# A change to a kernel

A Trainium2 kernel in raw Bass. Each change is traced through the code before it is run; then its result is given, and at the end why.

## The inputs

From the reference program:

~~~python
kernel_name = 'mk_pixart_seq_d4_seqx_r4_1579e8'
~~~

The reference program's inputs, by name, type and shape:

~~~text
x: float32 [2, 1024, 256]
cond_1024: float32 [2, 256]
ctx_1024: float32 [2, 77, 256]
mask_BxS2_bf1: bool [2, 77]
mask_SxS_bk0: bool [1024, 1024]
L0_xcond_w_ada: float32 [256, 2304]
L0_xcond_b_ada: float32 [2304]
L0_xcond_w_qkv: float32 [256, 768]
L0_xcond_b_qkv: float32 [768]
L0_xcond_w_so: float32 [256, 256]
L0_xcond_b_so: float32 [256]
L0_xcond_w_q: float32 [256, 256]
L0_xcond_b_q: float32 [256]
L0_xcond_w_kv: float32 [256, 512]
L0_xcond_b_kv: float32 [512]
L0_xcond_w_co: float32 [256, 256]
L0_xcond_b_co: float32 [256]
L0_xcond_w_m1: float32 [256, 2048]
L0_xcond_b_m1: float32 [2048]
L0_xcond_w_m2: float32 [1024, 256]
L0_xcond_b_m2: float32 [256]
L1_xcond_ln_gamma: float32 [256]
L1_xcond_ln_beta: float32 [256]
L1_xcond_Wq: float32 [256, 256]
L1_xcond_Wk: float32 [256, 256]
L1_xcond_Wv: float32 [256, 256]
L1_xcond_router_W: float32 [768, 3]
L1_xcond_router_b: float32 [3]
L1_xcond_e_w1: float32 [3, 768, 512]
L1_xcond_e_b1: float32 [3, 512]
L1_xcond_e_w2: float32 [3, 512, 256]
L1_xcond_e_b2: float32 [3, 256]
L1_xcond_gate_w1: float32 [768, 256]
L1_xcond_gate_b1: float32 [256]
L1_xcond_gate_w2: float32 [256, 256]
L1_xcond_gate_b2: float32 [256]
L1_xcond_out_w: float32 [256, 256]
L1_xcond_out_b: float32 [256]
L2_xcond_adaLN_W: float32 [256, 2304]
L2_xcond_adaLN_b: float32 [2304]
L2_xcond_norm1_w: float32 [256]
L2_xcond_qkv_W: float32 [256, 768]
L2_xcond_attn_out_W: float32 [256, 256]
L2_xcond_normc_w: float32 [256]
L2_xcond_cq_W: float32 [256, 256]
L2_xcond_ck_W: float32 [256, 256]
L2_xcond_cv_W: float32 [256, 256]
L2_xcond_co_W: float32 [256, 256]
L2_xcond_norm2_w: float32 [256]
L2_xcond_mlp_W1: float32 [256, 1024]
L2_xcond_mlp_b1: float32 [1024]
L2_xcond_mlp_W2: float32 [1024, 256]
L2_xcond_mlp_b2: float32 [256]
L3_xcond_W_mod: float32 [256, 1536]
L3_xcond_b_mod: float32 [1536]
L3_xcond_W_qkv: float32 [256, 768]
L3_xcond_b_qkv: float32 [768]
L3_xcond_W_proj: float32 [256, 256]
L3_xcond_b_proj: float32 [256]
L3_xcond_W_qc: float32 [256, 256]
L3_xcond_b_qc: float32 [256]
L3_xcond_W_kvc: float32 [256, 512]
L3_xcond_b_kvc: float32 [512]
L3_xcond_W_cproj: float32 [256, 256]
L3_xcond_b_cproj: float32 [256]
L3_xcond_W_mlp1: float32 [256, 1024]
L3_xcond_b_mlp1: float32 [1024]
L3_xcond_W_mlp2: float32 [1024, 256]
L3_xcond_b_mlp2: float32 [256]
~~~

## The kernel

This version passes the check below. Parts that the changes do not touch are left out, as marked.

~~~python
from contextlib import ExitStack
import numpy as np
import concourse.bass as bass
from concourse import mybir
F32 = mybir.dt.float32
BF16 = mybir.dt.bfloat16
U8 = mybir.dt.uint8
I32 = mybir.dt.int32
ALU = mybir.AluOpType
ACT = mybir.ActivationFunctionType
AX_X = mybir.AxisListType.X
P = 128
# ... lines 13 to 20 left out
LC = 77
# ... lines 22 to 27 left out
TPB = BLK // P
# ... lines 29 to 39 left out
TAKEN = -3.0e38
# ... lines 41 to 59 left out
class Count:
    def __init__(self, sem, step=1):
        self.sem, self.step, self.value, self.at, self.final = sem, step, 0, {}, False
    def tick(self, key):
        self.value += self.step
        assert not self.final or self.at[key] == self.value, (self.sem.name, key)
        self.at[key] = self.value
        return self.sem, self.step
    def also(self, key, of):
        self.at[key] = self.at[of]
# ... lines 70 to 72 left out
    def latest(self):
# ... lines 74 to 78 left out
        self.ap, self.left = ap, free
# ... lines 80 to 84 left out
        self.aps, self.left, self.at, self.final = aps, [()] * len(aps), {}, False
    def take(self, i, key, *left):
        slot = Slot(self.aps[i], self.left[i])
        self.left[i] = left
        self.at[key] = slot
        return slot
# ... lines 91 to 93 left out
        self.left, self.final = [()] * len(self.aps), True
class Mute:
    def then_inc(self, *args):
        return self
    def wait_ge(self, *args):
        return self
# ... lines 100 to 107 left out
    def wait_ge(self, sem, value):
        assert value > 0
        if self.met.get(sem.name, 0) < value:
            self.met[sem.name] = value
            self.e.wait_ge(sem, value)
# ... lines 113 to 115 left out
class Stage:
    beats = 1
# ... lines 118 to 123 left out
    def pool(self, po):
        return iter(())
# ... lines 126 to 131 left out
    for program, n in parts:
# ... lines 133 to 148 left out
def build_program(nc, a, out):
    with ExitStack() as ctx:
# ... lines 151 to 180 left out
        s_left = slots([r[:, 0:8 * LC].rearrange("p (a i n) -> p a i n", a=2, i=4) for r in topk_room])
        s_exp = slots([r[:, 8 * LC:12 * LC].rearrange("p (i n) -> p i n", i=4) for r in topk_room])
        top8 = slots([sb(f"top{i}", [P, 4, 3, 8]) for i in range(2)])
# ... lines 184 to 232 left out
        dense, turned = count("dense"), count("turned")
        probs, evac = count("probs"), count("evac")
        maxima, vec = count("maxima"), count("vec")
        pool_done = count("pool_done")
# ... lines 237 to 296 left out
        class Start(Stage):
# ... lines 298 to 309 left out
            def vector(self, ve):
# ... lines 311 to 315 left out
                ve.e.tensor_scalar(scondT[:, :, :], scondT[:, :, :], 0.5, 0.5, ALU.mult, ALU.add).then_inc(*vec.tick("sigmoid"))
                ve.wait_ge(*vec["sigmoid"])
                ve.e.tensor_tensor(scondT[:, :, :], scondT[:, :, :], condT[:, :, :], ALU.mult).then_inc(*vec.tick("silu"))
                for i, name in ((0, "L0_b_qkv"), (2, "L0_b_q"), (4, "L3_b_qkv"), (6, "L3_b_qc")):
                    c = COLS[name]
                    ve.e.tensor_scalar(bq[:, i:i + 2], cols[:, c:c + 2], 0.25, None, ALU.mult).then_inc(*vec.tick(("bq", i)))
                ve.e.tensor_scalar(half_cols[:, :], cols[:, :], 0.5, None, ALU.mult).then_inc(*vec.tick("half"))
                yield
            def scalar(self, ac):
                ac.wait_ge(*ld_cond["all"])
                ac.e.activation(scondT[:, :, :], condT[:, :, :], ACT.Tanh, scale=0.5).then_inc(*evac.tick("tanh_cond"))
                yield
            def pool(self, po):
                for i, (q, k) in enumerate(((q_buf[0], k_buf[0]), (q_buf[1], k_buf[1]), (window_q, window_k))):
                    if i:
                        po.wait_ge(*pool_done.latest)
                    po.e.memset(k[BIAS_ROW:STACK, :, :], -1.0).then_inc(*pool_done.tick(("k_rows", i, 0)))
                    po.wait_ge(*pool_done["k_rows", i, 0])
                    po.wait_ge(*pool_done.latest)
                    po.e.memset(k[BIAS_ROW:BIAS_ROW + 1, :, :], 0.0).then_inc(*pool_done.tick(("k_rows", i)))
                    po.wait_ge(*pool_done.latest)
                    po.e.memset(q[BIAS_ROW:BIAS_ROW + 1, :, :], 1.0).then_inc(*pool_done.tick(("q_rows", i)))
                po.wait_ge(*pool_done.latest)
                po.e.memset(V[:, :, :, D:DV], 1.0).then_inc(*pool_done.tick("V_ones"))
                po.wait_ge(*pool_done.latest)
                po.e.memset(V_high[:, :, :, D:DV], 1.0).then_inc(*pool_done.tick("V_high_ones"))
                for b in range(B):
                    po.wait_ge(*pool_done.latest)
                    po.e.memset(Vx[b][:, :, D:DV], 1.0).then_inc(*pool_done.tick(("Vx_ones", b)))
                    po.wait_ge(*pool_done.latest)
                    po.e.memset(kx_stack[b][BIAS_ROW:STACK, :, :], -1.0).then_inc(*pool_done.tick(("kx_rows", b, 0)))
                    po.wait_ge(*pool_done["kx_rows", b, 0])
                    po.wait_ge(*pool_done.latest)
                    po.e.memset(kx_stack[b][BIAS_ROW:BIAS_ROW + 1, :, :], 0.0).then_inc(*pool_done.tick(("kx_rows", b)))
                yield
# ... lines 351 to 357 left out
        class Mods(Stage):
# ... lines 359 to 443 left out
            def finish(self, ve, p, lo, hi):
                if self.name == "anchor":
                    if p == len(self.pieces) - 1:
                        ve.wait_ge(*vec[self.name, "copy", p])
                        ve.e.tensor_scalar(half_anchor[:, :, :], anchor1[:, :, :], 0.5, None, ALU.mult).then_inc(
                            *vec.tick("half_anchor"))
                    return
                for i, (_, sc) in enumerate(NORMS[self.name]):
# ... lines 452 to 458 left out
                    if self.name == "L2":
                        ve.wait_ge(*vec[self.name, "plus", i])
                        for c in range(CC):
                            col = COLS[("L2_n1", "L2_nc", "L2_n2")[i]] + c
                            ve.e.tensor_scalar(m[:, sc + c, :], m[:, sc + c, :], cols[:, col:col + 1], None, ALU.mult).then_inc(
# ... lines 464 to 474 left out
        def newton_step(ve, key, y, v, w, n):
            ve.e.tensor_tensor(w, y, y, ALU.mult).then_inc(*vec.tick((key, "root", n)))
            ve.wait_ge(*vec[key, "root", n])
            ve.e.scalar_tensor_tensor(out=w, in0=w, scalar=-0.5, in1=v, op0=ALU.mult, op1=ALU.mult).then_inc(
                *vec.tick((key, "root", n + 1)))
            ve.wait_ge(*vec[key, "root", n + 1])
            ve.e.scalar_tensor_tensor(out=y, in0=w, scalar=1.5, in1=y, op0=ALU.add, op1=ALU.mult).then_inc(
                *vec.tick((key, "root", n + 2)))
        def inverse_root(ve, key, y, room, var, eps):
# ... lines 484 to 489 left out
            ve.e.tensor_scalar(y.bitcast(I32), w.bitcast(I32), -1, ROOT_GUESS, ALU.mult, ALU.add).then_inc(
# ... lines 491 to 501 left out
        class Norm(Stage):
# ... lines 503 to 511 left out
            def vector(self, ve):
# ... lines 513 to 526 left out
                for t in self.tiles:
# ... lines 528 to 530 left out
                    ve.e.tensor_scalar(z.ap[:, 0:C], x[b][:, t, :], mv[b][:, t, 0:1], rstd[b][:, t:t + 1],
                                       ALU.subtract, ALU.mult).then_inc(*vec.tick((key, "z", t)))
# ... lines 533 to 555 left out
            def scalar(self, ac):
# ... lines 557 to 562 left out
                for t in self.tiles:
                    bl, i = divmod(t, TPB)
                    if i == TPB - 1:
                        ac.wait_ge(*turned[key, t])
                        for c in range(CC):
# ... lines 568 to 570 left out
                            for src, to, at, n in runs:
                                m = ac.e.activation(hT[b][:, to, c, at:at + n], banks[key, bl, c].ap[:, src:src + n], ACT.Identity,
                                                    scale=self.scale(c), bias=self.shift(c))
# ... lines 574 to 577 left out
        class Parts(Stage):
# ... lines 579 to 610 left out
            def scalar(self, ac):
# ... lines 612 to 614 left out
                for n, (c, bl) in enumerate(self.items):
# ... lines 616 to 620 left out
                    ac.e.activation(t.ap[:, :], banks[k].ap[:, :], ACT.Identity, scale=self.scale, bias=self.bias(c)).then_inc(
# ... lines 622 to 628 left out
            def pool(self, po):
                yield from rest(2 * self.pace)
                for c, bl in self.items:
                    if self.rope:
                        k = (self.key, c, bl)
                        t = work[k, "t"].ap[:, :]
                        po.wait_ge(*ld_rope["all"])
                        po.wait_ge(*vec[k, "shuffled"])
                        po.wait_ge(*pool_done.latest)
                        po.e.tensor_tensor(t, t, cosT, ALU.mult).then_inc(*pool_done.tick((k, "cos")))
                    yield from rest(2 * self.pace)
# ... lines 640 to 648 left out
            def split(self, ve, c, bl):
                k = (self.key, c, bl)
                t, p = work[k, "t"].ap[:, :], part_slots[k]
                if self.rope:
# ... lines 653 to 659 left out
                    ve.e.tensor_tensor(r.ap[:, :], r.ap[:, :], sinT, ALU.mult).then_inc(*vec.tick((k, "sin")))
# ... lines 661 to 745 left out
        class Attending(Stage):
# ... lines 747 to 750 left out
            def group(self, beat, lag, n):
                g, i = divmod(beat - self.lead - lag, self.period)
                return (g, i) if 0 <= g < self.groups and i < n else None
# ... lines 754 to 776 left out
            def finish_copy(self, ac, g):
# ... lines 778 to 781 left out
                ac.e.activation(f_slot.ap[:, :], banks[self.key, "pv", g].ap[:, :], ACT.Copy).then_inc(*evac.tick((self.key, "sum", g)))
# ... lines 783 to 789 left out
            def finish_out(self, ve, g):
# ... lines 791 to 800 left out
                for half in blocks_of(self.blk):
                    a0 = half * PAIR if self.blk is None else 0
                    ve.e.tensor_tensor(
                        o_view[self.b][:, half * TPB:(half + 1) * TPB, at:at + n * D].rearrange("p t (h d) -> p t h d", d=D),
                        v4[:, :, a0:a0 + n, 0:D], d.ap[:, :, a0:a0 + n].unsqueeze(3).to_broadcast([P, TPB, n, D]), ALU.mult).then_inc(
                        *vec.tick((self.key, "out", g, half)))
                    vec.also((self.key, "out", g), (self.key, "out", g, half))
        class Attention(Attending):
# ... lines 809 to 849 left out
            def sync(self, sp):
                for g in range(self.depth):
                    self.load(sp, g)
                for beat in range(self.beats):
                    if now := self.group(beat, self.rows_at + 2, 1):
# ... lines 855 to 863 left out
                    if now := self.group(beat, self.exp_at + self.n, 1):
# ... lines 865 to 867 left out
            def tensor(self, pe):
                turns = 0
                for beat in range(self.beats):
                    if now := self.group(beat, 0, self.n):
                        self.max_tile(pe, *now, turns)
                        turns += 1
                    if now := self.group(beat, self.rows_at + 1, 1):
# ... lines 875 to 882 left out
                    if now := self.group(beat, self.exp_at, self.n):
                        self.exp_tile(pe, *now)
                    if now := self.group(beat, self.pv_at, self.n):
                        if now[1] % 4 == 0:
                            self.pv(pe, now[0], now[1] // 4)
                    if now := self.group(beat, self.fin_at + self.late, 1):
                        g = now[0]
                        bank = banks.take(self.bank("max", turns), (self.key, "turn", g), (vec, (self.key, "out", g)))
# ... lines 891 to 893 left out
            def max_tile(self, pe, g, i, turn):
                bank = banks.take(self.bank("max", turn), (self.key, "max", g, i), (maxima, (self.key, g, i)))
# ... lines 896 to 914 left out
            def exp_tile(self, pe, g, i):
# ... lines 916 to 918 left out
                bank = banks.take(self.bank("exp", n), (self.key, "exp", g, i), (probs, (self.key, g, i)))
# ... lines 920 to 936 left out
            def pv(self, pe, g, kt):
# ... lines 938 to 946 left out
                for i in range(4 * kt, 4 * kt + 4):
# ... lines 948 to 950 left out
                    pe.wait_ge(*probs[self.key, g, i])
# ... lines 952 to 961 left out
            def scalar(self, ac):
                for beat in range(self.beats):
                    if now := self.group(beat, self.exp_at, self.n):
# ... lines 965 to 969 left out
                        ac.e.activation(p.ap[0:self.nk, :], banks[self.key, "exp", g, i].ap[0:self.nk, :], ACT.Exp).then_inc(
                            *probs.tick((self.key, g, i)))
                    if now := self.group(beat, self.fin_at, 1):
                        self.finish_copy(ac, now[0])
                    yield
            def vector(self, ve):
                for beat in range(self.beats):
                    if now := self.group(beat, self.fin_at + self.late + 1, 1):
                        self.finish_out(ve, now[0])
                    if now := self.group(beat, self.rows_at + 2, 1):
# ... lines 980 to 988 left out
                    if now := self.group(beat, 0, self.n):
                        self.max_of(ve, *now)
                    if now := self.group(beat, self.rows_at, 1):
# ... lines 992 to 1034 left out
        class TopK(Attending):
            lead, period, depth, lane, blk = 5, 16, 2, lane_a, None
            max_banks, exp_banks, pv_banks = (0, 1), (2, 3), (4,)
            def __init__(self, units, stacks_free):
                self.units, self.stacks_free = units, stacks_free
                self.groups = sum(u.groups for u in units)
                self.beats = self.lead + self.period * self.groups + 11
            def at(self, g):
                return self.units[g // 4], g % 4
# ... lines 1044 to 1048 left out
            def sync(self, sp):
                for g in range(self.depth):
                    self.load(sp, g)
                for beat in range(self.beats):
                    if now := self.group(beat, 14, 1):
# ... lines 1054 to 1056 left out
            def tensor(self, pe):
                turns = 0
                for beat in range(self.beats):
                    if now := self.group(beat, 0, 16):
                        if now[1] % 4 == 0:
                            self.scores(pe, *self.at(now[0]), now[1] // 4)
                    if now := self.group(beat, 7, 16):
                        if now[1] % 4 == 0:
                            self.turn(pe, *self.at(now[0]), now[1] // 4, turns)
                            turns += 1
                    if now := self.group(beat, 20, 1):
                        self.pv(pe, *self.at(now[0]))
                    if now := self.group(beat, 22, 1):
                        u, g = self.at(now[0])
                        bank = banks.take(self.bank("exp", turns), (u.key, "turn", g), (vec, (u.key, "out", g)))
                        u.finish_turn(pe, g, bank)
                        turns += 1
                    yield
# ... lines 1075 to 1081 stand in the diff
                pe.wait_ge(*ld_q[g % 2][u.key, g])
                for done, key in u.keys_ready:
                    pe.wait_ge(*done[key])
                q = of_four(q_stacks[u.key, g].ap)
                for i in range(TPB):
                    m = pe.e.matmul(bank.ap[:, i * LC:(i + 1) * LC], q[0:ROWS, n, i * P:(i + 1) * P],
                                    kx_stack[u.b][0:ROWS, g * u.heads + n, :], start=True, stop=True)
                m.then_inc(*max_scores.tick(k))
            def turn(self, pe, u, g, n, turns):
                k = (u.key, g, n)
                bank = banks.take(self.bank("exp", turns), (k, "turn"), (probs, (k, "turned")))
# ... lines 1093 to 1099 stand in the diff
            def pv(self, pe, u, g):
                bank = banks.take(4, (u.key, "pv", g), (evac, (u.key, "sum", g)))
                work.take(self.lane.work[6], (u.key, "sum", g), (turned, (u.key, "sum", g)))
                for f in bank.free:
                    pe.wait_ge(*f)
                for done, key in u.v_ready:
                    pe.wait_ge(*done[key])
                for n in range(4):
                    k = (u.key, g, n)
                    pe.wait_ge(*probs[k, "turned"])
# ... lines 1110 to 1112 left out
            def scalar(self, ac):
                for done, key in self.stacks_free:
                    ac.wait_ge(*done[key])
                for beat in range(self.beats):
                    if now := self.group(beat, 2, 16):
                        if now[1] % 4 == 0:
                            u, g = self.at(now[0])
# ... lines 1120 to 1126 stand in the diff
                    if now := self.group(beat, 7, 16):
                        if now[1] % 4 == 0:
                            u, g = self.at(now[0])
                            k = (u.key, g, now[1] // 4)
                            for f in work[k, "prob"].free:
                                ac.wait_ge(*f)
                            ac.wait_ge(*turned[k])
                            ac.e.activation(work[k, "prob"].ap[0:LC, :], banks[k, "turn"].ap[0:LC, :], ACT.Copy).then_inc(
                                *probs.tick((k, "turned")))
                    if now := self.group(beat, 21, 1):
# ... lines 1137 to 1139 left out
            def vector(self, ve):
                for done, key in self.stacks_free:
                    ve.wait_ge(*done[key])
                for beat in range(self.beats):
                    if now := self.group(beat, 1, 16):
                        u, g = self.at(now[0])
                        self.keep_16(ve, (u.key, g, now[1] // 4), now[1] // 4, now[1] % 4)
                    if now := self.group(beat, 23, 1):
# ... lines 1148 to 1153 stand in the diff
                if step == 0:
                    top = top8.take(n % 2, k, (probs, (k, TPB - 1)))
                    for f in top.free:
                        ve.wait_ge(*f)
# ... lines 1158 to 1165 stand in the diff
                        ve.e.max(top8[k].ap[:, i, 1, :], left[:, 0, i, :]).then_inc(*vec.tick((k, "top", 1, i)))
                else:
                    turn = step // 2
                    for f in s_left[k].free:
                        ve.wait_ge(*f)
                    for i in range(TPB):
                        ve.wait_ge(*vec[k, "top", turn, i])
# ... lines 1173 to 1184 stand in the diff
                for done, key in self.row_free:
                    sp.wait_ge(*done[key])
                if self.gate is not None:
                    n, at = self.gate
                    sp.wait_ge(*st_mod[n])
                    sp.e.dma_start(tmc[r][:, 0, :], rows_dram[n][b, at:at + C].partition_broadcast(P)).then_inc(
# ... lines 1191 to 1195 left out
            def pre_add(self, po):
# ... lines 1197 to 1200 left out
                if self.gate is not None:
                    po.wait_ge(*pool_done.latest)
                    po.e.tensor_tensor(tmc[r][:, 1, :], tmc[r][:, 1, :], tmc[r][:, 0, :], ALU.mult).then_inc(
                        *pool_done.tick((self.key, "row")))
                    po.wait_ge(*pool_done[self.key, "row"])
                for t in self.tiles:
                    po.wait_ge(*vec[self.norm.key, "z", t])
                    po.wait_ge(*pool_done.latest)
# ... lines 1209 to 1212 left out
            def rows_left(self):
                left = []
                if self.gate is not None:
                    left.append((vec, (self.key, "y", self.tiles[-1] - 1)))
                if self.bias is not None:
                    left.append((pool_done, (self.key, "pre", self.tiles[-1])))
                return left
            def add_vector(self, ve, tp, bank, y):
# ... lines 1221 to 1231 left out
                ve.e.tensor_tensor(y.ap[:, :].rearrange("p (t f) -> p t f", t=2), src, tmc[r][:, 0:1, :].to_broadcast([P, 2, C]),
                                   ALU.mult).then_inc(*vec.tick((self.key, "y", tp)))
            def add_pool(self, po, tp, y):
# ... lines 1235 to 1240 left out
                po.wait_ge(*pool_done.latest)
# ... lines 1242 to 1249 left out
        class OutProject(Adding):
            def __init__(self, lane, b, name, wname, attn, norm, gate, bias, row_free, roll=False, blk=None, r=None):
# ... lines 1252 to 1254 left out
                if roll:
                    self.steps = [("turn", bl, c) for bl in range(NB) for c in range(CC)]
                    self.steps += [("pair", tp, i) for tp in range(0, NT, 2) for i in range(2)]
                else:
                    self.steps = []
                    for bl in blocks_of(blk):
                        self.steps += [("turn", bl, c) for c in range(CC)]
                        self.steps += [("pair", bl * TPB + tp, i) for tp in range(0, TPB, 2) for i in range(2)]
                self.beats = len(self.steps) + 2
            def pool(self, po):
                self.pre_add(po)
                yield
                for what, tp, i in self.steps:
                    yield
                    if what == "pair" and i == 1 and self.gate is not None:
                        self.add_pool(po, tp, work[self.key, "y", tp])
            def tensor(self, pe):
# ... lines 1272 to 1274 left out
                for what, at, i in self.steps:
                    if what == "turn":
# ... lines 1277 to 1311 left out
            def scalar(self, ac):
                for what, bl, c in self.steps:
                    if what == "turn":
# ... lines 1315 to 1319 left out
                        for to, src, at, n in runs:
                            for f in work[self.key, to, c].free:
                                ac.wait_ge(*f)
                            m = ac.e.activation(work[self.key, to, c].ap[:, at:at + n], banks[k].ap[:, src:src + n], ACT.Copy)
# ... lines 1324 to 1331 left out
        class Mlp(Adding):
            def __init__(self, lane, b, name, norm, gated_unit, gate, bias, row_free, blk=None, r=None):
# ... lines 1334 to 1341 left out
                self.beats = (len(self.blocks) * self.nj + 1) * self.per + 3
            def at(self, beat):
                n, i = divmod(beat, self.per)
                return (self.blocks[n // self.nj], n % self.nj, i) if 0 <= n < len(self.blocks) * self.nj else (0, 0, None)
# ... lines 1346 to 1348 left out
            def pool(self, po):
                self.pre_add(po)
                for beat in range(self.beats):
                    bl, j, i = self.at(beat - self.per)
                    if j == self.nj - 1 and i == self.per - 1:
                        for tp in (bl * TPB, bl * TPB + 2):
                            self.add_pool(po, tp, work[self.key, "y", tp])
                    yield
            def tensor(self, pe):
# ... lines 1358 to 1361 left out
                for beat in range(self.beats):
# ... lines 1363 to 1404 left out
            def scalar(self, ac):
                for beat in range(self.beats):
                    bl, j, i = self.at(beat)
                    key = (self.key, bl, j, 0)
                    if i == 1:
# ... lines 1410 to 1415 left out
                        if self.gated_unit:
                            ac.e.activation(act.ap[:, :], banks[key].ap[:, :], ACT.Tanh, scale=0.5, bias=half).then_inc(
# ... lines 1418 to 1423 left out
                        ac.e.activation(hid.ap[:, :], banks[key].ap[:, :], ACT.Identity, scale=0.5, bias=half).then_inc(
                            *evac.tick((key, "half")))
                    if i == 3 and not self.gated_unit:
                        act = work[key, "act"].ap[:, :]
                        ac.wait_ge(*vec[key, "cubic"])
                        ac.e.activation(act, act, ACT.Tanh, scale=float(2 * 0.044715 * np.sqrt(2 / np.pi))).then_inc(
                            *evac.tick((key, "tanh")))
                    yield
            def vector(self, ve):
                for beat in range(self.beats):
                    bl, j, i = self.at(beat)
                    if i == 2:
                        key = (self.key, bl, j, 0)
                        act, hid = work[key, "act"].ap[:, :], work[key, "hid"].ap[:, :]
                        if self.gated_unit:
                            ve.wait_ge(*evac[key, "half"])
                            ve.e.scalar_tensor_tensor(out=hid, in0=act, scalar=1.0, in1=hid, op0=ALU.add, op1=ALU.mult).then_inc(
                                *vec.tick((key, "silu")))
                        else:
                            ve.wait_ge(*evac[key, "half"])
                            ve.e.scalar_tensor_tensor(out=act, in0=act, scalar=1 / 0.044715, in1=hid, op0=ALU.add, op1=ALU.mult).then_inc(
                                *vec.tick((key, "cubic")))
                    if i == 5 and self.gated_unit:
# ... lines 1447 to 1450 left out
                        ve.e.scalar_tensor_tensor(out=hid, in0=banks[key].ap[:, :], scalar=cols[:, self.c1 + 8 + j:self.c1 + 9 + j],
                                                  in1=hid, op0=ALU.add, op1=ALU.mult).then_inc(*vec.tick((key, "hid")))
                    bl, j, i = self.at(beat - self.per)
                    if i == 0 and not self.gated_unit:
# ... lines 1455 to 1457 left out
                        ve.e.scalar_tensor_tensor(out=hid, in0=act, scalar=1.0, in1=hid, op0=ALU.add, op1=ALU.mult).then_inc(
# ... lines 1459 to 1464 left out
        class Context(Stage):
# ... lines 1466 to 1510 left out
            def scalar(self, ac):
                for c in range(CC):
# ... lines 1513 to 1520 left out
                    for dst, event in ((t.ap[:, 0:B * LC], "t"), (p.ap[:, 0, 0:B * LC], "p0")):
                        ac.e.activation(dst, banks[k].ap[:, 0:B * LC], ACT.Identity, scale=1.0, bias=bias).then_inc(
                            *evac.tick((k, event)))
                    yield
            def vector(self, ve):
                n = B * LC
                for b in range(B):
                    if self.masked:
                        ve.wait_ge(*ld_const["all"])
                        ve.e.tensor_scalar(kx_row[b][:, :], key_u8[:, b, :], 1.0, -MASKED, ALU.subtract, ALU.mult).then_inc(
# ... lines 1531 to 1555 left out
            def pool(self, po):
                if self.rows_pool:
                    for b in range(B):
                        for done, key in self.kx_free[b]:
                            po.wait_ge(*done[key])
                        po.wait_ge(*pool_done.latest)
                        po.e.memset(kx_stack[b][BIAS_ROW:BIAS_ROW + 1, :, :], 0.0).then_inc(*pool_done.tick((self.key, "rows", b)))
                yield
# ... lines 1564 to 1599 left out
        class ContextNorm(Stage):
            beats = 3
# ... lines 1602 to 1626 left out
            def vector(self, ve):
                yield
                for b in range(B):
# ... lines 1630 to 1639 left out
                    ve.e.tensor_scalar(z, z, cst[b][:, 6:7], cst[b][:, 9:10], ALU.subtract, ALU.mult).then_inc(*vec.tick((k, "z")))
                yield
            def scalar(self, ac):
# ... lines 1643 to 1646 left out
                for b in range(B):
                    ac.wait_ge(*turned["ctx_norm", b])
                    ac.e.activation(ctxT[:, :, b, :], banks["ctx_norm", b].ap[:, 0:CC * LC].rearrange("p (c l) -> p c l", c=CC),
                                    ACT.Copy).then_inc(*evac.tick(("ctx_norm", b)))
                yield
        class Mask(Stage):
            beats = 10
# ... lines 1654 to 1664 left out
            def vector(self, ve):
                yield
                ve.wait_ge(*ld_mask["mask"])
                for i in range(NT):
                    yield
                    ve.e.tensor_scalar(mask_bias[:, i, :], mask_u8[:, i, :], 1.0, -MASKED, ALU.subtract, ALU.mult).then_inc(
# ... lines 1671 to 1673 left out
        class QueryRows(Stage):
            def __init__(self, after):
                self.after = after
            def pool(self, po):
                for done, key in self.after:
                    po.wait_ge(*done[key])
                for i in range(2):
                    po.wait_ge(*pool_done.latest)
                    po.e.memset(xq_stacks.aps[i][BIAS_ROW:BIAS_ROW + 1, :, :], 1.0).then_inc(*pool_done.tick(("xq_rows", i)))
                yield
        class KeyRows(Stage):
            def __init__(self, name, keys, queries, after):
                self.name, self.keys, self.queries, self.after = name, keys, queries, after
            def pool(self, po):
                for done, key in self.after:
                    po.wait_ge(*done[key])
                for i, k in enumerate(self.keys):
                    po.wait_ge(*pool_done.latest)
                    po.e.memset(k[BIAS_ROW:STACK, :, :], -1.0).then_inc(*pool_done.tick((self.name, i, 0)))
                    po.wait_ge(*pool_done[self.name, i, 0])
                    po.wait_ge(*pool_done.latest)
                    po.e.memset(k[BIAS_ROW:BIAS_ROW + 1, :, :], 0.0).then_inc(*pool_done.tick((self.name, i, 1)))
                    pool_done.also((self.name, i), (self.name, i, 1))
                for i, q in enumerate(self.queries):
                    po.wait_ge(*pool_done.latest)
                    po.e.memset(q[BIAS_ROW:BIAS_ROW + 1, :, :], 1.0).then_inc(*pool_done.tick((self.name, i, 2)))
                    pool_done.also((self.name, i), (self.name, i, 2))
                yield
        class Ones(Stage):
            def __init__(self, name, v, after):
                self.name, self.v, self.after = name, v, after
            def pool(self, po):
                for done, key in self.after:
                    po.wait_ge(*done[key])
                po.wait_ge(*pool_done.latest)
                po.e.memset(self.v[:, :, :, D:DV], 1.0).then_inc(*pool_done.tick(self.name))
                yield
        class Prototypes(Stage):
            beats = 13
# ... lines 1713 to 1723 left out
            def tensor(self, pe):
# ... lines 1725 to 1754 left out
                turn = 1
# ... lines 1756 to 1765 left out
            def scalar(self, ac):
                n = B * LC
                yield
                for i, (key, done, width) in enumerate((("wq", turned, CC * C), ("k", dense, CC * n), ("v", dense, CC * n))):
# ... lines 1770 to 1772 left out
                    ac.e.activation(self.room(i)[:, 0:width], banks["proto", key].ap[:, 0:width], ACT.Copy).then_inc(
# ... lines 1774 to 1776 left out
                ac.e.activation(wq_k1.rearrange("p c b l -> p (c b l)"), banks["proto", "scores"].ap[:, 0:CC * n], ACT.Copy).then_inc(
                    *evac.tick(("proto", "scores")))
                for name, width in self.wide:
                    yield
                    ac.wait_ge(*dense["proto", name])
                    for b in range(B):
                        ac.e.activation(wt[name][0:LC, CC + b, :], banks["proto", (name, b)].ap[0:LC, 0:width], ACT.Copy).then_inc(
# ... lines 1784 to 1786 left out
        class Experts(Adding):
# ... lines 1788 to 1819 left out
            def tensor(self, pe):
# ... lines 1821 to 1887 left out
                for n in range(E * self.nj + 1):
                    ex, j = divmod(n, self.nj)
# ... lines 1890 to 1953 left out
            def down(self, pe, ex, j, pair):
                key = self.key
                if j == 0:
# ... lines 1957 to 1959 left out
                    pe.wait_ge(*ld_w[f"L1w2_{ex}"][f"L1w2_{ex}"])
                pe.wait_ge(*vec[(key, ex, j), "hid"])
# ... lines 1962 to 1966 left out
                if pair:
                    m.then_inc(*dense.tick(((key, ex, j), "down")))
                else:
                    m.then_inc(*dense.tick(((key, ex, j), "down", 0)))
            def silu_scalar(self, ac, k2, col):
# ... lines 1972 to 1977 left out
                ac.e.activation(act.ap[:, :], banks[k2].ap[:, :], ACT.Tanh, scale=0.5, bias=bias).then_inc(*evac.tick((k2, "act")))
                for f in hid.free:
                    ac.wait_ge(*f)
                ac.e.activation(hid.ap[:, :], banks[k2].ap[:, :], ACT.Identity, scale=0.5, bias=bias).then_inc(*evac.tick((k2, "half")))
            def silu_vector(self, ve, k2):
                act, hid = work[k2, "act"].ap[:, :], work[k2, "hid"].ap[:, :]
                ve.wait_ge(*evac[k2, "half"])
                ve.e.scalar_tensor_tensor(out=hid, in0=act, scalar=1.0, in1=hid, op0=ALU.add, op1=ALU.mult).then_inc(*vec.tick((k2, "hid")))
            def scalar(self, ac):
# ... lines 1987 to 1991 left out
                ac.e.activation(w4, w4, ACT.Exp, scale=float(C) ** -0.5).then_inc(*evac.tick((key, "w", "exp")))
# ... lines 1993 to 1998 left out
                ac.e.activation(wT.ap[0:LC, :], banks[key, "w"].ap[0:LC, :], ACT.Copy).then_inc(*evac.tick((key, "w")))
# ... lines 2000 to 2010 left out
                ac.e.activation(prow[:, :, :], prow[:, :, :], ACT.Exp, scale=1.0).then_inc(*evac.tick((key, "p", "exp")))
# ... lines 2012 to 2017 left out
                ac.e.activation(pT.ap[0:E, :], banks[key, "p"].ap[0:E, :], ACT.Copy).then_inc(*evac.tick((key, "p")))
# ... lines 2019 to 2021 left out
                for tp in range(0, TPB, 2):
                    ac.wait_ge(*dense[key, "bias", tp])
                    ac.e.activation(routed[:, tp:tp + 2, :], banks[key, ("bias", tp)].ap[:, :].rearrange("p (t f) -> p t f", t=2),
                                    ACT.Copy).then_inc(*evac.tick((key, "bias", tp)))
                yield
                for n in range(E * self.nj + 1):
                    yield from rest(2)
                    if n < E * self.nj:
                        ex, j = divmod(n, self.nj)
# ... lines 2031 to 2037 left out
                for c in range(CC):
# ... lines 2039 to 2042 left out
                    ac.e.activation(rT.ap[:, :], banks[key, "rT", c].ap[:, :], ACT.Copy).then_inc(*evac.tick((key, "rT", c)))
                    yield
                for tp in range(0, TPB, 2):
# ... lines 2046 to 2049 left out
                    ac.e.activation(y, y, ACT.Tanh, scale=0.5).then_inc(*evac.tick((key, "y", tp)))
                    yield
                    yield
            def softmax(self, ve, what, src, dst, n, mx, sm):
# ... lines 2054 to 2063 left out
                ve.e.tensor_tensor(dst, dst, sm.unsqueeze(2).to_broadcast([P, TPB, n]), ALU.mult).then_inc(*vec.tick((key, what, "soft")))
            def vector(self, ve):
# ... lines 2066 to 2081 left out
                for n in range(E * self.nj + 1):
                    ex, j = divmod(n, self.nj)
                    yield from rest(3)
                    if n < E * self.nj:
                        self.silu_vector(ve, (key, ex, j))
                    yield
                    if n and j == 0:
                        for i in range(TPB):
                            if i == 0:
                                ve.wait_ge(*dense[(key, ex - 1, self.nj - 1), "down", 0])
                            if i == 2:
                                ve.wait_ge(*dense[(key, ex - 1, self.nj - 1), "down"])
                            if ex == 1:
                                ve.wait_ge(*evac[key, "bias", 2])
                            else:
                                ve.wait_ge(*vec[key, "routed", ex - 2, i])
                            ve.e.scalar_tensor_tensor(
                                out=routed[:, i, :], in0=banks[key, "acc", ex - 1, i // 2].ap[:, (i % 2) * C:(i % 2 + 1) * C],
                                scalar=prow[:, i, ex - 1:ex], in1=routed[:, i, :], op0=ALU.mult, op1=ALU.add).then_inc(
                                *vec.tick((key, "routed", ex - 1, i)))
# ... lines 2102 to 2109 left out
                for tp in range(0, TPB, 2):
# ... lines 2111 to 2126 left out
                    ve.e.tensor_scalar(y, y, 0.5, 0.5, ALU.mult, ALU.add).then_inc(*vec.tick((key, "sigmoid", tp)))
                    ve.wait_ge(*vec[key, "sigmoid", tp])
                    ve.wait_ge(*vec[key, "o", tp, "b"])
                    ve.e.tensor_tensor(y, r, y, ALU.mult).then_inc(*vec.tick((key, "out", tp)))
            def pool(self, po):
                yield from rest(self.beats - 1)
                for tp in range(0, TPB, 2):
                    t = self.bl * TPB + tp
                    po.wait_ge(*vec[self.norm.key, "z", t + 1])
                    po.wait_ge(*vec[self.key, "out", tp])
                    xt = x[self.b][:, t:t + 2, :]
                    po.wait_ge(*pool_done.latest)
                    po.e.tensor_tensor(xt, xt, work[self.key, "y", tp].ap[:, :].rearrange("p (t f) -> p t f", t=2), ALU.add).then_inc(
                        *pool_done.tick((self.key, "x", t)))
                yield
# ... lines 2142 to 2201 left out
        prototypes, before = Prototypes(lane_d), None
        last_win = [(exp_scores, (S_[1]["win"].key, 7, 3))]
        for b in range(B):
            st, rows = S_[b], S_[b]["rows"]
            in_lane = (lane_d, lane_a)[b]
            for bl in range(NB):
                top = st["topk", bl] = TopKBlock(b, bl, st["xq"], context0, [(dense, (st["xq"].key, 1, bl))])
                co = st["co", bl] = OutProject(in_lane, b, "L0co", "L0co", top, st["n2"], ("L0", 5 * C), a["L0_b_co"], rows, blk=bl)
# ... lines 2210 to 2304 left out
        load_l2so = Load(["L2so"], (dense, (two_["so"].key, NT - 2)))
        load_l2q = Load(["L2q"], (dense, (two_["xq"].key, 1, 1)))
        load_l2kv = Load(["L2k", "L2v"], (dense, (context0.key, "v", B - 1)))
        load_l2co = Load(["L2co"], (dense, (two_["co", 1].key, NT - 2)))
        after_l1 = [(dense, (two_["e", 1].key, "o", 2)), (dense, (two_["e", 1].key, "g", 2)), (dense, (two_["e", 1].key, "all"))]
        load_l2m = Load(["L2m1", "L2m2"], *after_l1)
        load_l3 = Load(["L3qkv", "L3so", "L3q", "L3kv", "L3co"], *after_l1)
# ... lines 2312 to 2318 stand in the diff
        third = KeyRows("third", [third_k], [third_q], [(exp_scores, (two_["self2"].key, 7, 31)), (maxima, (two_["self2"].key, 7, 31))])
        query_rows = QueryRows([(vec, ((two_["q2"].key, 1, 1), "sum"))])
        v_high2 = Ones("V_high_ones2", V_high, after_l1)
        v_late = Ones("V_late_ones", V_late, [(dense, (two_["co2"].key, NT - 2))])
        phases = [
            ([], [Start(mods["L0"])]),
# ... lines 2325 to 2331 left out
            ([topk_rest], of(0, ("co", 0), ("n3", 0), ("mlp", 0)) + [prototypes]
             + of(0, ("e", 0, "n"), ("e", 0)) + [early(0, ("co", 1))] + of(0, ("co", 1), ("n3", 1), ("mlp", 1)),
             [Rest(1), load_l1, load_l1m, Rest(3 * (load_l1.beats + load_l1m.beats))]),
# ... lines 2335 to 2346 left out
        def tensor_program(pe):
            for lanes in phases:
                weave(*[[(s.tensor(pe), s.beats) for s in lane] for lane in lanes])
        def vector_program(ve):
            for lanes in phases:
                weave(*[[(s.vector(ve), s.beats) for s in lane] for lane in lanes])
        def scalar_program(ac):
            for lanes in phases:
                weave(*[[(s.scalar(ac), s.beats) for s in lane] for lane in lanes])
        def pool_program(po):
            for lanes in phases:
                weave(*[[(s.pool(po), s.beats) for s in lane] for lane in lanes])
        def sync_program(sp):
            for lanes in phases:
                weave(*[[(s.sync(sp), s.beats) for s in lane] for lane in lanes])
# ... lines 2362 to 2406 left out
~~~

## The check

Each version is built for the chip and then run in the instruction-level simulator with its race detector on. The run must end, and the outputs must be finite and agree with the reference within bounds. A version can fail by a data race, a semaphore race, a deadlock, NaN or inf, wrong values, a read of memory that it has not written, or a refusal by the build. The simulator fills memory that was never written with NaN and refuses most reads of bytes that still belong to an earlier tile.

## Change 1, to the kernel above

~~~diff
--- before.py
+++ after.py
@@ -1075,7 +1075,7 @@
             def scores(self, pe, u, g, n):
                 k = (u.key, g, n)
                 bank = banks.take(self.bank("max", n), k, (probs, (k, TPB - 1)), (vec, (k, "left", 0, TPB - 1)))
-                s_left.take(n % 2, k, (vec, (k, "kept")))
+                s_left.take(n % 2, k, (pool_done, (k, "kept")))
                 s_exp.take(n % 2, k, (turned, k))
                 for f in bank.free:
                     pe.wait_ge(*f)
@@ -1093,7 +1093,7 @@
                 work.take(self.lane.work[(g * 4 + n) % 6], (k, "prob"), (pv_sums, k))
                 for f in bank.free:
                     pe.wait_ge(*f)
-                pe.wait_ge(*vec[k, "kept"])
+                pe.wait_ge(*pool_done[k, "kept"])
                 for i in range(TPB):
                     m = pe.e.transpose(bank.ap[0:LC, i * P:(i + 1) * P], s_exp[k].ap[:, i, :], ident[:, :])
                 m.then_inc(*turned.tick(k))
@@ -1120,7 +1120,10 @@
                             k = (u.key, g, now[1] // 4)
                             for f in s_exp[k].free:
                                 ac.wait_ge(*f)
-                            ac.wait_ge(*vec[k, "left", 0, TPB - 1])
+                            ac.wait_ge(*vec[k, "top", 0, TPB - 1])
+                            ac.e.activation(top8[k].ap[:, :, 2, 0:1], top8[k].ap[:, :, 0, 0:1], ACT.Copy, scale=-1.0).then_inc(
+                                *probs.tick((k, "low")))
+                            ac.wait_ge(*probs[k, "low"])
                             for i in range(TPB):
                                 ac.e.activation(s_exp[k].ap[:, i, :], banks[k].ap[:, i * LC:(i + 1) * LC], ACT.Exp,
                                                 bias=top8[k].ap[:, i, 2, 0:1]).then_inc(*probs.tick((k, i)))
@@ -1148,6 +1151,19 @@
                         u, g = self.at(now[0])
                         u.finish_out(ve, g)
                     yield
+            def pool(self, po):
+                for beat in range(self.beats):
+                    if now := self.group(beat, 5, 16):
+                        if now[1] % 4 == 0:
+                            u, g = self.at(now[0])
+                            k = (u.key, g, now[1] // 4)
+                            left, ex = s_left[k].ap, s_exp[k].ap
+                            po.wait_ge(*probs[k, TPB - 1])
+                            po.wait_ge(*vec[k, "left", 1, TPB - 1])
+                            po.wait_ge(*pool_done.latest)
+                            po.e.scalar_tensor_tensor(out=ex[:, :, :], in0=left[:, 1, :, :], scalar=TAKEN, in1=ex[:, :, :],
+                                                      op0=ALU.is_equal, op1=ALU.mult).then_inc(*pool_done.tick((k, "kept")))
+                    yield
             def keep_16(self, ve, k, n, step):
                 sc = banks[k].ap[:, 0:TPB * LC].rearrange("p (i n) -> p i n", n=LC)
                 left = s_left[k].ap
@@ -1158,8 +1174,6 @@
                     ve.wait_ge(*max_scores[k])
                     for i in range(TPB):
                         ve.e.max(top.ap[:, i, 0, :], sc[:, i, :]).then_inc(*vec.tick((k, "top", 0, i)))
-                    ve.wait_ge(*vec[k, "top", 0, TPB - 1])
-                    ve.e.tensor_scalar(top.ap[:, :, 2, 0:1], top.ap[:, :, 0, 0:1], -1.0, None, ALU.mult).then_inc(*vec.tick((k, "low")))
                 elif step == 2:
                     for i in range(TPB):
                         ve.wait_ge(*vec[k, "left", 0, i])
@@ -1173,12 +1187,6 @@
                         ve.e.match_replace(out=left[:, turn, i, :], in_to_replace=top8[k].ap[:, i, turn, :],
                                            in_values=sc[:, i, :] if turn == 0 else left[:, 0, i, :], imm_value=TAKEN).then_inc(
                             *vec.tick((k, "left", turn, i)))
-                    if turn:
-                        ve.wait_ge(*probs[k, TPB - 1])
-                        ve.wait_ge(*vec[k, "left", 1, TPB - 1])
-                        ex = s_exp[k].ap
-                        ve.e.scalar_tensor_tensor(out=ex[:, :, :], in0=left[:, 1, :, :], scalar=TAKEN, in1=ex[:, :, :],
-                                                  op0=ALU.is_equal, op1=ALU.mult).then_inc(*vec.tick((k, "kept")))
         class Adding(Stage):
             def load_rows(self, sp):
                 b, r = self.b, self.r
@@ -2312,7 +2320,7 @@
         load_l3m = Load(["L3m1", "L3m2"], (pv_sums, (two_["self2"].key, 7, "all")), *after_l1)
         mask = Mask([(dense, (two_["mlp", 1].key, "all")), (dense, (two_["mlp", 1].key, "ups"))])
         top_last = two_["topk", 1].key
-        topk_left = [(turned, (top_last, 3, n)) for n in range(2, 4)] + [(vec, ((top_last, 3, 3), "kept"))]
+        topk_left = [(turned, (top_last, 3, n)) for n in range(2, 4)] + [(pool_done, ((top_last, 3, 3), "kept"))]
         topk_first = TopK(of(0, ("topk", 0)), last_win)
         topk_rest = TopK(of(0, ("topk", 1)) + of(1, ("topk", 0), ("topk", 1)), last_win)
         k_rows2 = KeyRows("k_rows2", k_buf, (), topk_left)
~~~

### Trace

1. Hunks in order.
- `scores`: the free event of `s_left` slot n % 2 becomes `(pool_done, (k, "kept"))`.
- `turn`: the PE wait before the transposes of `s_exp[k]` becomes `pool_done[k, "kept"]`.
- `scalar`: the wait on `vec[k, "left", 0, TPB - 1]` becomes one on `vec[k, "top", 0, TPB - 1]`. A Copy with scale -1.0 writes `top8[k].ap[:, :, 2, 0:1]` and ticks `probs (k, "low")`, followed by a wait on it.
- A new `pool` generator holds the masked multiply into `s_exp[k]` on GpSimd, ticking `pool_done (k, "kept")`.
- `keep_16`, step 0: the VectorE negation and its preceding wait leave.
- `keep_16`, step 3: the VectorE multiply leaves, with its waits on `probs[k, 3]` and `vec[k, "left", 1, 3]`.
- `topk_left`: the last event is renamed to `pool_done`.

2. Does the PE see finished masked values? In `turn` it waits on `pool_done[k, "kept"]`. The increment hangs on the GpSimd multiply, which itself waited on `probs[k, TPB - 1]` (the Exps of `s_exp`) and `vec[k, "left", 1, TPB - 1]` (the last match_replace). Both inputs have landed, and completion on GpSimd means the write reached SBUF. The next Exp into that slot is held by `s_exp.take(n % 2, k, (turned, k))`. That chain holds.

3. Slot reuse of `s_left`. For n = 0, step 1 writes `left[:, 0]`, step 2 takes maxima from it, step 3 writes `left[:, 1]`, and GpSimd reads `left[:, 1]`. n = 2 uses the same slot: at step 1 VectorE runs `for f in s_left[k].free: ve.wait_ge(*f)`, now the GpSimd event of n = 0. The overwrite of half 0 and later of half 1 both follow. For the last tile, (3, 3), the renamed entry in `topk_left` carries the event to the stages that take the room over. Good for the first, middle and last trips.

4. Reuse of `top8`. Removed from VectorE are waits on `probs[k, 3]` and `vec[k, "left", 1, 3]`. Tile n + 2 begins with `for f in top.free`, which waits on `probs (k, 3)`, so the bias reads and the "low" read of tile n are over before maxima overwrite column set 0. Column set 1 of tile n is read by the match_replaces of step 3. It is rewritten at step 2 of tile n + 2, after a wait on `vec[k, "left", 0, i]` for n + 2. `Count.tick` accumulates, and the VectorE queue is strict FIFO, with ticks on the instructions, so a count reached there includes the earlier step 3 ticks. No hazard.

5. The bias value. ScalarE waits for `vec[k, "top", 0, 3]`, the last of four max instructions, copies -max for four tiles, then waits on `probs[k, "low"]` before `bias=top8[k].ap[:, i, 2, 0:1]`. Read-after-write on one engine is guarded. out = func(scale * in + bias) with scale -1.0 gives the same value the removed multiply gave. Column 2 is rewritten for n + 2 only after earlier Exps in the same FIFO queue, and after `vec` ticks that followed `probs (k, 3)`. Clean.

6. What did the old ScalarE wait order besides the bias? The Exp reads `banks[k].ap[:, i * LC:(i + 1) * LC]`, PSUM bank "max" for n. VectorE at step 1, turn 0, runs match_replace with `in_values=sc[:, i, :] if turn == 0`, where `sc = banks[k].ap[:, 0:TPB * LC]`: the same bank, all 128 partitions. Under the old code, `vec[k, "left", 0, TPB - 1]` was the fourth and last of these reads, so ScalarE entered the bank after VectorE left it.

7. After the change, run n = 0. VectorE: four maxima on the bank, ticks "top" 0..3. Step 1: wait for `s_left` free (empty for the first tile), wait for `vec[k, "top", 0, i]`, then match_replace i = 0..3, each reading 77 columns of the bank. ScalarE: wait for "top" 3, one small Copy over 4 elements, wait for "low", then four Exps reading 4 × 77 = 308 fp32 columns, 1232 bytes of the 2048-byte bank. Both streams start from VectorE's "top" ticks. Is there a wait of VectorE on `probs` at step 1? The printed step 1 lines wait on `s_left[k].free` and `vec` only. Is there a wait of ScalarE on "left"? It was the replaced line, and `s_exp[k].free` concerns `turned` of an older tile. `probs[k, "low"]` is ScalarE's own event.

8. Does beat spacing separate them? Step 1 sits at beat 2 and the Exps at beat 2 as well; beats only order instructions inside each engine's program. Nothing orders across the two. Even two reads matter: the Trainium skill, PSUM — Partial Sum Buffer, says that ScalarE and VectorE touching one bank and quadrant at once raises a collision, reads against reads included, and that the readers mostly get wrong data. For a middle trip (n = 2 of group 1) and the last (3, 3) the same pair is open. It is therefore unordered on each of the tiles.

9. Could the following PE use of the bank also be loose? `banks.take` still lists both `(probs, (k, TPB - 1))` and `(vec, (k, "left", 0, TPB - 1))`, so the next matmuls wait for both readers. That part is ordered.

10. GpSimd operand legality: `left` and `ex` are views of `topk_room`, SBUF tiles; no PSUM operand. Whether `scalar_tensor_tensor` is accepted on that engine with is_equal the Trainium skill does not say, and no printed line shows it there.

11. Deadlock? The multiply is issued at beat offset 5, after step 3 (offset 4) and the Exps (offset 2), and before `turn` at 7. Its own inputs do not depend on "kept" of the same tile, and its new dependents include later tiles, the transposes and the stages that wait on `topk_left`. Other GpSimd work in neighbouring lanes sits in front of it; their full waits are partly left out, and the printed ones show no cycle. The semaphore has one incrementing engine, and `po.wait_ge(*pool_done.latest)` precedes the instruction.

12. Weighing: the ScalarE Exps and the VectorE match_replaces of turn 0 are unordered on one PSUM bank from the very first TopK tile. Refusal of the new GpSimd instruction or a deadlock remains only a possibility with no printed support. The forecast is a PSUM bank conflict reported as a race.

Verdict before the run: it fails with a data race (chance of passing: 10 in 100).

### Result

The version was refused by the build.

~~~text
ValueError: I-27705: Engine Pool is invalid for TensorScalarPtr instruction. Must be DVE. A scalar_tensor_tensor runs only on the Vector engine (DVE), and the compiler refuses the program. Use nc.vector.scalar_tensor_tensor
  line 2366, in pool_program: weave(*[[(s.pool(po), s.beats) for s in lane] for lane in lanes])
  line 142, in weave: next(one, None)
  line 134, in beats_of: next(program, None)
  line 1164, in pool: po.e.scalar_tensor_tensor(out=ex[:, :, :], in0=left[:, 1, :, :], scalar=TAKEN, in1=ex[:, :, :],
~~~

## Trying a fix

The message refuses `po.e.scalar_tensor_tensor` in the new `pool` generator, line 1164: the instruction, encoded as TensorScalarPtr, runs only on DVE. Step 10 left this open. Lines 2366, 142 and 134 are only the callers. The build stopped there, so nothing was simulated. A repair that keeps the multiply on Pool needs a form accepted there; `tensor_tensor` with `ALU.mult` is already used on Pool. Its mask can be made in place in `left[:, 1]` by a VectorE `tensor_scalar`, whose result Pool awaits. That also spares VectorE the wait on the Exps. Steps 6 to 8 hold as well: the Exps and the turn 0 `match_replace` reads share `banks[k]` unordered, so the wait on `vec[k, "left", 0, TPB - 1]` returns before the Exps.

~~~diff
--- before.py
+++ after.py
@@ -1125,4 +1125,5 @@
                                 *probs.tick((k, "low")))
                             ac.wait_ge(*probs[k, "low"])
+                            ac.wait_ge(*vec[k, "left", 0, TPB - 1])
                             for i in range(TPB):
                                 ac.e.activation(s_exp[k].ap[:, i, :], banks[k].ap[:, i * LC:(i + 1) * LC], ACT.Exp,
@@ -1160,8 +1161,8 @@
                             left, ex = s_left[k].ap, s_exp[k].ap
                             po.wait_ge(*probs[k, TPB - 1])
-                            po.wait_ge(*vec[k, "left", 1, TPB - 1])
+                            po.wait_ge(*vec[k, "mask"])
                             po.wait_ge(*pool_done.latest)
-                            po.e.scalar_tensor_tensor(out=ex[:, :, :], in0=left[:, 1, :, :], scalar=TAKEN, in1=ex[:, :, :],
-                                                      op0=ALU.is_equal, op1=ALU.mult).then_inc(*pool_done.tick((k, "kept")))
+                            po.e.tensor_tensor(ex[:, :, :], left[:, 1, :, :], ex[:, :, :], ALU.mult).then_inc(
+                                *pool_done.tick((k, "kept")))
                     yield
             def keep_16(self, ve, k, n, step):
@@ -1188,4 +1189,8 @@
                                            in_values=sc[:, i, :] if turn == 0 else left[:, 0, i, :], imm_value=TAKEN).then_inc(
                             *vec.tick((k, "left", turn, i)))
+                    if turn:
+                        ve.wait_ge(*vec[k, "left", 1, TPB - 1])
+                        ve.e.tensor_scalar(left[:, 1, :, :], left[:, 1, :, :], TAKEN, None, ALU.is_equal).then_inc(
+                            *vec.tick((k, "mask")))
         class Adding(Stage):
             def load_rows(self, sp):
~~~

Pool now receives an instruction form it already runs, with SBUF operands. The mask is 1.0 or 0.0, so the product is unchanged, and "kept" follows both the mask and the Exps, still guarding slot reuse. The restored wait separates the two readers of the PSUM bank. Remaining risks are a cycle through Pool work of neighbouring lanes, whose lines are partly left out, and the scaled Copy on ScalarE. Both look smaller than the evidence for passing. Chance of passing: 80 in 100.

The patched version passed the check.

The run confirms that the build accepts the split and that the check passes; the patched version was not run on a chip. For the check, the patch cures the refusal. It gives up part of the move, since the mask stays on VectorE as one `tensor_scalar`, and the overlap of the Exps with the turn 0 `match_replace` calls. The code shows that the restored ScalarE wait orders the two readers of the bank, but no run tested it alone, so the runs do not show whether the check needed it.

## Why change 1 failed

The build's own rule decides: `scalar_tensor_tensor` belongs to the Vector engine alone. Before the change `keep_16` issued it as `ve.e.scalar_tensor_tensor`, which kept these lines legal; shapes, buffers and waits play no part. The second fault has its own rule, which no run showed on its own: ScalarE and VectorE need an order between their accesses to one PSUM bank and quadrant, reads included.

On a chip. The build refuses this version, so no program exists and nothing reaches a chip.

The trace in hindsight. Step 12 went wrong, and the verdict with it. Step 10 found rightly that no printed line shows `scalar_tensor_tensor` on GpSimd and left the question open; step 12 then ranked refusal as "only a possibility with no printed support" and forecast a reported race. There was a hint: every `scalar_tensor_tensor` printed in the passing kernel is issued on `ve.e`, while the printed `po.e` calls are `memset` and `tensor_tensor`. That pattern stops short of stating the ban. A refusal also precedes any race, since the simulator needs a built program.

The second fault, traced in steps 6 to 8, was never run, because the build stopped first. The patched version does not have it: the added `ac.wait_ge(*vec[k, "left", 0, TPB - 1])` restores the order. Its pass does not show whether the check would have reported that overlap.

To carry over. When a change moves an instruction to another engine, first check that the build accepts that instruction there, by looking for that engine issuing it in passing code; a `scalar_tensor_tensor` is refused on GpSimd, and the refusal comes before any race.
